# Finer-grained start and finish of the pre-LN GNN kernel: first loads split by tile and chunk, the last output block handled in column pieces

A Trainium2 kernel in raw Bass, reviewed for correctness before it was run.

## The reference

~~~python
import numpy as np
import jax
import jax.numpy as jnp
def _softmax(x, axis=-1):
    return jax.nn.softmax(x, axis=axis)
def _gelu(x):
    return jax.nn.gelu(x, approximate=True)
def _silu(x):
    return jax.nn.silu(x)
def _sigmoid(x):
    return jax.nn.sigmoid(x)
def _layernorm(x, axis=-1, eps=1e-05):
    m = jnp.mean(x, axis=axis, keepdims=True)
    v = jnp.var(x, axis=axis, keepdims=True)
    return (x - m) / jnp.sqrt(v + eps)
def _scatter_add(tgt, idx, src, axis=0):
    return tgt.at[idx].add(src)
def _segment_sum(src, seg, n):
    return jax.ops.segment_sum(src, seg, n)
kernel_name = 'mk_adj_preln_d1_adj_r2_21d00f'
def setup_inputs(seed: int=0):
    np.random.seed(seed)
    _w = jnp.asarray
    def _rec_inputs():
        import jax
        import jax.numpy as jnp
        _gk = jax.random.key(seed)
        x = -0.0002928 + 1 * jax.random.normal(jax.random.fold_in(_gk, 1), (4096, 256), jnp.float32)
        _a = jax.random.bernoulli(jax.random.fold_in(_gk, 2), 0.000488281, (4096, 4096))
        _a = jnp.logical_or(_a, jnp.swapaxes(_a, -1, -2))
        _a = jnp.logical_or(_a, jnp.eye(4096, dtype=bool))
        _af = _a.astype(jnp.float32)
        _af = _af * jax.random.uniform(jax.random.fold_in(_gk, 3), (4096, 4096), jnp.float32, 0.05, 1)
        adj = _af
        return (x, adj)
    x, adj = _rec_inputs()
    def _L0_gnn_setup():
        import jax, jax.numpy as jnp
        import numpy as np
        N_NODES = 4096
        DIM = 256
        key = jax.random.key(seed)
        k1, k2, k3, k4 = jax.random.split(key, 4)
        x = jax.random.normal(k1, (N_NODES, DIM), dtype=jnp.float32)
        adj = jax.random.uniform(k2, (N_NODES, N_NODES), dtype=jnp.float32)
        bound = 1.0 / np.sqrt(DIM)
        W = jax.random.uniform(k3, (DIM, DIM), minval=-bound, maxval=bound, dtype=jnp.float32)
        b = jax.random.uniform(k4, (DIM,), minval=-bound, maxval=bound, dtype=jnp.float32)
        return {'x': x, 'adj': adj, 'W': W, 'b': b}
    _L0_gnn_all = _L0_gnn_setup()
    _L0_gnn_in = {k: v for k, v in _L0_gnn_all.items() if k in ('W', 'b')}
    del _L0_gnn_all
    return {'x': x, 'adj': adj, 'L0_gnn_W': _L0_gnn_in['W'], 'L0_gnn_b': _L0_gnn_in['b']}
def reference(x, adj, L0_gnn_W, L0_gnn_b):
    import jax
    import jax.numpy as jnp
    def _L0_gnn_ref(x, adj, W, b):
        import jax, jax.numpy as jnp
        import numpy as np
        N_NODES = 4096
        DIM = 256
        agg = jnp.matmul(adj, x)
        out = jnp.matmul(agg, W.T) + b
        return jax.nn.relu(out)
    h = jnp.maximum(_layernorm(x, axis=-1), 0.0)
    x = x + _L0_gnn_ref(h, adj, L0_gnn_W, L0_gnn_b)
    return x
_drawn_inputs = setup_inputs
def setup_inputs(seed=0):
    import zlib
    import numpy as np
    out = dict(_drawn_inputs(seed))
    spreads = {}
    factors = {'L0_gnn_b': 2.722}
    for name, (base, spread) in spreads.items():
        noise = np.random.default_rng([zlib.crc32(name.encode()), seed]).standard_normal(out[name].shape)
        drawn = base * np.exp(spread * noise) if base else spread * noise
        out[name] = jnp.asarray(drawn.astype(out[name].dtype))
    for name, factor in factors.items():
        out[name] = (out[name] * factor).astype(out[name].dtype)
    return out
~~~

## The kernel before

This version passed the check below.

~~~python
import concourse.bass as bass
from concourse import mybir
from contextlib import ExitStack
P = 128
def bass_preln_gnn_residual(
    nc: bass.Bass,
    x: bass.AP,
    x_t: bass.AP,
    adj_t: bass.AP,
    w_t: bass.AP,
    b_cols: bass.AP,
    out_t: bass.AP,
):
    fp32 = mybir.dt.float32
    fp32r = mybir.dt.float32r
    ALU = mybir.AluOpType
    ACT = mybir.ActivationFunctionType
    N, D = x.shape
    TILES = N // P
    KB = D // P
    BANK = 512
    CHUNKS = 2
    GW = CHUNKS * BANK
    GROUPS = N // GW
    LAST = GROUPS - 1
    SUMS = KB * CHUNKS
    U = 4
    QUADS = TILES // U
    AHEAD = 2
    EPS = 1e-5
    WARM_UP = 12
    x_v = x.rearrange("(p t) d -> p t d", t=TILES)
    adj_v = adj_t.rearrange("(p t) i -> p t i", t=TILES)
    xt_v = x_t.rearrange("(o p) i -> p o i", p=P)
    out_v = out_t.rearrange("(o p) i -> p o i", p=P)
    wt_v = w_t.rearrange("(k p) o -> p k o", p=P)
    ctx = ExitStack()
    with ctx:
        def sb(name, shape, dt=fp32):
            return ctx.enter_context(nc.sbuf_tensor(name, shape, dt))
        def sem(name):
            return ctx.enter_context(nc.semaphore(name))
        x_sb = sb("x_sb", [P, TILES, D])
        w_sb = sb("w_sb", [P, KB, D])
        w_hi = sb("w_hi", [P, KB, D], fp32r)
        w_lo = sb("w_lo", [P, KB, D], fp32r)
        b_sb = sb("b_sb", [P, KB])
        minus_half = sb("minus_half", [P, 1])
        eps_d = sb("eps_d", [P, 1])
        total = sb("total", [P, U])
        neg_mean = sb("neg_mean", [P, U])
        squares = sb("squares", [P, U, D])
        square_sum = sb("square_sum", [P, U])
        var_d = sb("var_d", [P, U])
        rstd = sb("rstd", [P, U])
        warm = sb("warm", [P, BANK], mybir.dt.bfloat16)
        centred = sb("centred", [P, U, D])
        h_ring = sb("h_ring", [P, U, 2, D], fp32r)
        h_store = sb("h_store", [P, TILES, 2, D])
        adj_in = sb("adj_in", [P, U, GW])
        adj_hi = sb("adj_hi", [P, U, GW], fp32r)
        adj_lo = sb("adj_lo", [P, U, GW], fp32r)
        agg_hi = sb("agg_hi", [P, KB, GW], fp32r)
        agg_lo = sb("agg_lo", [P, KB, GW], fp32r)
        xt_sb = sb("xt_sb", [P, KB, GW])
        out_sb = sb("out_sb", [P, KB, GW])
        banks = [ctx.enter_context(nc.psum_tensor(f"bank{i}", [P, BANK], fp32)) for i in range(2 * SUMS)]
        s_w = sem("w_landed")
        s_b = sem("b_landed")
        s_x0 = sem("first_x_landed")
        s_x = sem("x_landed")
        s_adj = [sem(f"adj_landed{i}") for i in range(U)]
        s_xt = sem("xt_landed")
        s_const = sem("constants_ready")
        s_warm = sem("warm_ready")
        s_whi = sem("w_hi_made")
        s_wlo = sem("w_lo_made")
        s_total = sem("total_made")
        s_mean = sem("neg_mean_made")
        s_square = sem("square_sum_made")
        s_var = sem("var_d_made")
        s_rstd = sem("rstd_made")
        s_centred = sem("centred_made")
        s_hhi = sem("h_hi_made")
        s_hlo = sem("h_lo_made")
        s_hst = [sem(f"h_stored{k}") for k in range(U)]
        s_hring = sem("h_staged")
        s_hi = sem("adj_hi_made")
        s_lo = sem("adj_lo_made")
        s_pe = sem("tiles_summed")
        s_chunk = sem("last_group_chunks_summed")
        s_ahi = sem("agg_hi_made")
        s_alo = sem("agg_lo_made")
        s_prod = sem("w_products_done")
        s_relu = sem("relu_made")
        s_sum = sem("residual_added")
        s_out = sem("out_stored")
        s_last = [sem(f"out_stored_last{i}") for i in range(SUMS)]
        block = ctx.enter_context(nc.Block())
        def bank(g, block_, c):
            return banks[(g % 2) * SUMS + c * KB + block_]
        GROUP_BANKS = [(c, kb) for c in range(CHUNKS) for kb in range(KB)]
        def chunk(c):
            return slice(c * BANK, (c + 1) * BANK)
        @block.sync
        def _(sp):
            def load_x(q, tiles):
                at = bass.ds(q * U + AHEAD, tiles)
                sp.dma_start(x_sb[:, at, :], x_v[:, at, :]).then_inc(s_x, 16)
            def load_adj(g, q, k, fresh):
                if not fresh:
                    sp.wait_ge(s_hi, g * TILES + (q - 1) * U + k + 1)
                    sp.wait_ge(s_lo, g * TILES + (q - 1) * U + k + 1)
                sp.dma_start(adj_in[:, k, :], adj_v[:, bass.ds(q * U + k, 1), g * GW:(g + 1) * GW]
                             ).then_inc(s_adj[k], 16)
            def keep_h(q, k):
                sp.wait_ge(s_hlo, q * U + k + 1)
                sp.dma_start(h_store[:, bass.ds(q * U + k, 1), :, :], h_ring[:, k, :, :].bitcast(fp32)).then_inc(s_hst[k], 16)
            def quad0(q, x_tiles):
                sp.wait_ge(s_x, 16 * q)
                load_x(q, x_tiles)
                for k in range(U):
                    load_adj(0, q, k, False)
                    keep_h(q - 1, k)
            sp.dma_start(x_sb[:, 0:AHEAD, :], x_v[:, 0:AHEAD, :]).then_inc(s_x0, 16)
            load_adj(0, 0, 0, True)
            load_x(0, U)
            for k in range(1, U):
                load_adj(0, 0, k, True)
            with sp.Fori(1, QUADS - 1) as q:
                quad0(q, U)
            quad0(QUADS - 1, U - AHEAD)
            for k in range(U):
                load_adj(1, 0, k, False)
                keep_h(QUADS - 1, k)
            for g in range(1, GROUPS):
                with sp.Fori(1 if g == 1 else 0, QUADS) as q:
                    for k in range(U):
                        load_adj(g, q, k, False)
            for i, (c, o) in enumerate(GROUP_BANKS):
                sp.wait_ge(s_sum, LAST * SUMS + i + 1)
                at = LAST * GW + c * BANK
                sp.dma_start(out_v[:, o, at:at + BANK], out_sb[:, o, chunk(c)]).then_inc(s_last[i], 16)
            for s in s_last:
                sp.wait_ge(s, 16)
            sp.wait_ge(s_out, 16 * LAST)
        @block.gpsimd
        def _(pool):
            nc.gpsimd.memset(minus_half[:], -0.5).then_inc(s_const, 1)
            nc.gpsimd.memset(eps_d[:], D * EPS).then_inc(s_const, 1)
            pool.dma_start(w_sb[:], wt_v).then_inc(s_w, 16)
            pool.dma_start(b_sb[:], b_cols).then_inc(s_b, 16)
            pool.wait_ge(s_const, 2)
            def root(t, k, fresh):
                pool.wait_ge(s_square, t + 1)
                nc.gpsimd.tensor_tensor(var_d[:, k:k + 1], square_sum[:, k:k + 1], eps_d[:],
                                        ALU.add).then_inc(s_var, 1)
                pool.wait_ge(s_var, t + 1)
                if not fresh:
                    pool.wait_ge(s_hlo, t - U + 1)
                nc.gpsimd.tensor_tensor(rstd[:, k:k + 1], var_d[:, k:k + 1], minus_half[:],
                                        ALU.pow).then_inc(s_rstd, 1)
            for t in range(AHEAD):
                root(t, t, True)
            for k in range(U):
                root(k + AHEAD, (k + AHEAD) % U, k + AHEAD < U)
            with pool.Fori(1, QUADS - 1) as q:
                for k in range(U):
                    root(q * U + k + AHEAD, (k + AHEAD) % U, False)
            for t in range(TILES - U + AHEAD, TILES):
                root(t, t % U, False)
            pool.dma_start(xt_sb[:], xt_v[:, :, 0:GW]).then_inc(s_xt, 16)
            for g in range(LAST):
                pool.wait_ge(s_sum, (g + 1) * SUMS)
                pool.dma_start(out_v[:, :, g * GW:(g + 1) * GW], out_sb[:]).then_inc(s_out, 16)
                pool.dma_start(xt_sb[:], xt_v[:, :, (g + 1) * GW:(g + 2) * GW]).then_inc(s_xt, 16)
        @block.vector
        def _(dve):
            def adj_rest(g, q, k):
                dve.wait_ge(s_hi, g * TILES + q * U + k + 1)
                nc.vector.tensor_tensor(adj_lo[:, k, :], adj_in[:, k, :], adj_hi[:, k, :].bitcast(fp32),
                                        ALU.subtract).then_inc(s_lo, 1)
            def add_up(t, k):
                nc.vector.reduce_sum(total[:, k:k + 1], x_sb[:, bass.ds(t, 1), :],
                                     mybir.AxisListType.XY).then_inc(s_total, 1)
            def centre(t, k, fresh):
                dve.wait_ge(s_total, t + 1)
                if not fresh:
                    dve.wait_ge(s_square, t - U + 1)
                nc.vector.tensor_scalar(neg_mean[:, k:k + 1], total[:, k:k + 1], -1.0 / D, None,
                                        ALU.mult).then_inc(s_mean, 1)
                dve.wait_ge(s_mean, t + 1)
                nc.vector.tensor_scalar(centred[:, k, :], x_sb[:, bass.ds(t, 1), :],
                                        neg_mean[:, k:k + 1], 0.0, ALU.add, ALU.max
                                        ).then_inc(s_centred, 1)
            def h_rest(t, k):
                dve.wait_ge(s_hhi, t + 1)
                nc.vector.scalar_tensor_tensor(out=h_ring[:, k, 1, :], in0=centred[:, k, :],
                                               scalar=rstd[:, k:k + 1],
                                               in1=h_ring[:, k, 0, :].bitcast(fp32),
                                               op0=ALU.mult, op1=ALU.subtract).then_inc(s_hlo, 1)
            def quad0(q, first, last):
                for k in range(U):
                    t = q * U + k
                    ka = (k + AHEAD) % U
                    ahead = not (last and k + AHEAD >= U)
                    adj_rest(0, q, k)
                    if ahead:
                        if k == 0:
                            dve.wait_ge(s_x, 16 * (q + 1))
                        add_up(t + AHEAD, ka)
                    h_rest(t, k)
                    if ahead:
                        centre(t + AHEAD, ka, first and k + AHEAD < U)
            nc.vector.memset(warm[:], 0.0).then_inc(s_warm, 1)
            dve.wait_ge(s_x0, 16)
            for t in range(AHEAD):
                add_up(t, t)
                centre(t, t, True)
            quad0(0, True, False)
            with dve.Fori(1, QUADS - 1) as q:
                quad0(q, False, False)
            quad0(QUADS - 1, False, True)
            dve.wait_ge(s_whi, 1)
            nc.vector.scalar_tensor_tensor(out=w_lo[:], in0=w_sb[:], scalar=D ** 0.5,
                                           in1=w_hi[:].bitcast(fp32),
                                           op0=ALU.mult, op1=ALU.subtract).then_inc(s_wlo, 1)
            def sums_rest(g):
                for i, (c, kb) in enumerate(GROUP_BANKS):
                    dve.wait_ge(s_ahi, g * SUMS + i + 1)
                    nc.vector.tensor_tensor(agg_lo[:, kb, chunk(c)], bank(g, kb, c)[:],
                                            agg_hi[:, kb, chunk(c)].bitcast(fp32),
                                            ALU.subtract).then_inc(s_alo, 1)
            def add_residual(g):
                dve.wait_ge(s_xt, 16 * (g + 1))
                for i, (c, o) in enumerate(GROUP_BANKS):
                    dve.wait_ge(s_relu, g * SUMS + i + 1)
                    nc.vector.tensor_tensor(out_sb[:, o, chunk(c)], out_sb[:, o, chunk(c)],
                                            xt_sb[:, o, chunk(c)], ALU.add).then_inc(s_sum, 1)
            for g in range(1, GROUPS):
                for k in range(U):
                    adj_rest(g, 0, k)
                sums_rest(g - 1)
                for k in range(U):
                    adj_rest(g, 1, k)
                add_residual(g - 1)
                with dve.Fori(2, QUADS) as q:
                    for k in range(U):
                        adj_rest(g, q, k)
            sums_rest(LAST)
            add_residual(LAST)
        @block.scalar
        def _(act):
            def adj_rounded(g, q, k, fresh):
                n = g * TILES + q * U + k
                act.wait_ge(s_adj[k], 16 * (g * QUADS + q + 1))
                if not fresh:
                    act.wait_ge(s_pe, n - U + 1)
                nc.scalar.activation(adj_hi[:, k, :], adj_in[:, k, :], ACT.Copy).then_inc(s_hi, 1)
            def square_up(t, k, fresh):
                act.wait_ge(s_mean, t + 1)
                if not fresh:
                    act.wait_ge(s_rstd, t - U + 1)
                nc.scalar.activation(squares[:, k, :], x_sb[:, bass.ds(t, 1), :], ACT.Square,
                                     bias=neg_mean[:, k:k + 1], accum_out=square_sum[:, k:k + 1]
                                     ).then_inc(s_square, 1)
            def h_rounded(q, k, fresh):
                t = q * U + k
                act.wait_ge(s_rstd, t + 1)
                if not fresh:
                    act.wait_ge(s_pe, t - U + 1)
                    act.wait_ge(s_hst[k], 16 * q)
                act.wait_ge(s_centred, t + 1)
                nc.scalar.activation(h_ring[:, k, 0, :], centred[:, k, :],
                                     ACT.Copy, scale=rstd[:, k:k + 1]).then_inc(s_hhi, 1)
            def stage_h(q, k, fresh):
                if fresh:
                    act.wait_ge(s_hst[k], 16 * QUADS)
                nc.scalar.activation(h_ring[:, k, :, :], h_store[:, bass.ds(q * U + k, 1), :, :],
                                     ACT.Copy).then_inc(s_hring, 1)
            def quad0(q, first, last):
                for k in range(U):
                    adj_rounded(0, q, k, first)
                    h_rounded(q, k, first)
                    if not (last and k + 1 == U):
                        square_up(q * U + k + 1, (k + 1) % U, first and k + 1 < U)
            square_up(0, 0, True)
            quad0(0, True, False)
            with act.Fori(1, QUADS - 1) as q:
                quad0(q, False, False)
            quad0(QUADS - 1, False, True)
            act.wait_ge(s_w, 16)
            nc.scalar.activation(w_hi[:], w_sb[:], ACT.Copy, scale=D ** 0.5).then_inc(s_whi, 1)
            def sums_rounded(g):
                if g >= 1:
                    act.wait_ge(s_prod, g * SUMS)
                if g < LAST:
                    act.wait_ge(s_pe, (g + 1) * TILES)
                for i, (c, kb) in enumerate(GROUP_BANKS):
                    if g == LAST:
                        act.wait_ge(s_chunk, c + 1)
                    nc.scalar.activation(agg_hi[:, kb, chunk(c)], bank(g, kb, c)[:], ACT.Copy
                                         ).then_inc(s_ahi, 1)
            def relu_out(g):
                if g >= 1:
                    act.wait_ge(s_out, 16 * g)
                for i, (c, o) in enumerate(GROUP_BANKS):
                    act.wait_ge(s_prod, g * SUMS + i + 1)
                    nc.scalar.activation(out_sb[:, o, chunk(c)], bank(g, o, c)[:],
                                         ACT.Relu, bias=b_sb[:, o:o + 1]).then_inc(s_relu, 1)
            def quad(g, q, fresh):
                for k in range(U):
                    adj_rounded(g, q, k, False)
                    stage_h(q, k, fresh)
            act.wait_ge(s_b, 16)
            for g in range(1, GROUPS):
                quad(g, 0, g == 1)
                sums_rounded(g - 1)
                quad(g, 1, False)
                relu_out(g - 1)
                with act.Fori(2, QUADS) as q:
                    quad(g, q, False)
            sums_rounded(LAST)
            relu_out(LAST)
        @block.tensor
        def _(pe):
            PASSES = ((0, 0), (0, 1), (1, 0))
            adj_parts = (adj_hi, adj_lo)
            def sum_chunks(g, q, k, chunks, start, arrived):
                n = g * TILES + q * U + k
                for kb in range(KB):
                    for hp, ap in PASSES:
                        if kb == 0 and not arrived:
                            if (hp, ap) == (0, 0):
                                if g == 0:
                                    pe.wait_ge(s_hhi, n + 1)
                                else:
                                    pe.wait_ge(s_hring, n - TILES + 1)
                                pe.wait_ge(s_hi, n + 1)
                            elif ap == 1:
                                pe.wait_ge(s_lo, n + 1)
                            elif g == 0:
                                pe.wait_ge(s_hlo, n + 1)
                        for c in chunks:
                            last = nc.tensor.matmul(bank(g, kb, c)[:], h_ring[:, k, hp, kb * P:(kb + 1) * P],
                                                    adj_parts[ap][:, k, chunk(c)],
                                                    start=start and (hp, ap) == (0, 0),
                                                    stop=(hp == 1), skip_group_check=True)
                return last
            def quad(g, q, first):
                for k in range(U):
                    sum_chunks(g, q, k, range(CHUNKS), first and k == 0, False).then_inc(s_pe, 1)
            def last_quad():
                for c in range(CHUNKS):
                    for k in range(U):
                        last = sum_chunks(LAST, QUADS - 1, k, [c], False, c > 0)
                    last.then_inc(s_chunk, 1)
            def w_product(g):
                for c in range(CHUNKS):
                    pe.wait_ge(s_alo, g * SUMS + (c + 1) * KB)
                    for o in range(KB):
                        for kb in range(KB):
                            for wp, ap in PASSES:
                                last = nc.tensor.matmul(bank(g, o, c)[:],
                                                        (w_hi, w_lo)[wp][:, kb, o * P:(o + 1) * P],
                                                        (agg_hi, agg_lo)[ap][:, kb, chunk(c)],
                                                        start=(kb == 0 and (wp, ap) == (0, 0)),
                                                        stop=(kb == KB - 1 and wp == 1))
                        last.then_inc(s_prod, 1)
            pe.wait_ge(s_warm, 1)
            for _ in range(WARM_UP):
                nc.tensor.matmul(bank(1, 0, 0)[:], warm[:, 0:P], warm[:], start=True, stop=True)
            quad(0, 0, True)
            with pe.Fori(1, QUADS) as q:
                quad(0, q, False)
            pe.wait_ge(s_wlo, 1)
            for g in range(1, GROUPS):
                if g >= 2:
                    pe.wait_ge(s_relu, (g - 1) * SUMS)
                quad(g, 0, True)
                w_product(g - 1)
                with pe.Fori(1, QUADS if g < LAST else QUADS - 1) as q:
                    quad(g, q, False)
            last_quad()
            w_product(LAST)
def kernel(x, adj, L0_gnn_W, L0_gnn_b):
    import numpy as np
    import concourse.bacc as bacc
    from concourse.bass_utils import run_bass_kernel_spmd
    x, adj, w, b = (np.asarray(a) for a in (x, adj, L0_gnn_W, L0_gnn_b))
    nodes, features = x.shape
    arrays = {
        "x_dram": np.ascontiguousarray(x),
        "x_t_dram": np.ascontiguousarray(x.T),
        "adj_t_dram": np.ascontiguousarray(adj.T),
        "w_t_dram": np.ascontiguousarray(w.T),
        "b_cols_dram": np.ascontiguousarray(b.reshape(features // P, P).T),
    }
    nc = bacc.Bacc("TRN2", target_bir_lowering=False, num_devices=1)
    args = [nc.dram_tensor(name, a.shape, mybir.dt.from_np(a.dtype), kind="ExternalInput").ap()
            for name, a in arrays.items()]
    out_t = nc.dram_tensor("out_t_dram", (features, nodes), mybir.dt.float32, kind="ExternalOutput").ap()
    bass_preln_gnn_residual(nc, *args, out_t)
    r = run_bass_kernel_spmd(nc, [arrays], core_ids=[0])
    return np.ascontiguousarray(r.results[0]["out_t_dram"].T)
~~~

## The change

The change shortens the head and the tail of the pipeline. The first two x tiles and the two chunks of the first adjacency tile get their own DMAs and semaphores, so that statistics, rounding and the first matmuls start as soon as their own part has landed, and the first quad makes the low half of h earlier on the Vector engine. At the end, the last 512-column output block is computed, passed through ReLU, added to the residual and stored as two 256-column halves, so that the epilogue of the first half overlaps the W product of the second.

~~~diff
--- before.py
+++ after.py
@@ -66,11 +66,12 @@
         out_sb = sb("out_sb", [P, KB, GW])
         banks = [ctx.enter_context(nc.psum_tensor(f"bank{i}", [P, BANK], fp32)) for i in range(2 * SUMS)]
         s_w = sem("w_landed")
         s_b = sem("b_landed")
-        s_x0 = sem("first_x_landed")
+        s_x0 = [sem(f"first_x_landed{t}") for t in range(AHEAD)]
         s_x = sem("x_landed")
         s_adj = [sem(f"adj_landed{i}") for i in range(U)]
+        s_adj0 = [sem(f"first_adj_landed{c}") for c in range(CHUNKS)]
         s_xt = sem("xt_landed")
         s_const = sem("constants_ready")
         s_warm = sem("warm_ready")
         s_whi = sem("w_hi_made")
@@ -85,8 +86,9 @@
         s_hlo = sem("h_lo_made")
         s_hst = [sem(f"h_stored{k}") for k in range(U)]
         s_hring = sem("h_staged")
         s_hi = sem("adj_hi_made")
+        s_hi0 = sem("first_adj_hi_chunks_made")
         s_lo = sem("adj_lo_made")
         s_pe = sem("tiles_summed")
         s_chunk = sem("last_group_chunks_summed")
         s_ahi = sem("agg_hi_made")
@@ -94,15 +96,23 @@
         s_prod = sem("w_products_done")
         s_relu = sem("relu_made")
         s_sum = sem("residual_added")
         s_out = sem("out_stored")
-        s_last = [sem(f"out_stored_last{i}") for i in range(SUMS)]
+        s_last = [sem(f"out_stored_last{i}") for i in range(SUMS + 1)]
         block = ctx.enter_context(nc.Block())
         def bank(g, block_, c):
             return banks[(g % 2) * SUMS + c * KB + block_]
         GROUP_BANKS = [(c, kb) for c in range(CHUNKS) for kb in range(KB)]
         def chunk(c):
             return slice(c * BANK, (c + 1) * BANK)
+        def pieces(g):
+            whole = [(c, o, 0, BANK) for c, o in GROUP_BANKS]
+            if g < LAST:
+                return whole
+            c, o, _, _ = whole.pop()
+            return whole + [(c, o, 0, BANK // 2), (c, o, BANK // 2, BANK)]
+        def within(c, a, b):
+            return slice(c * BANK + a, c * BANK + b)
         @block.sync
         def _(sp):
             def load_x(q, tiles):
                 at = bass.ds(q * U + AHEAD, tiles)
@@ -121,12 +131,16 @@
                 load_x(q, x_tiles)
                 for k in range(U):
                     load_adj(0, q, k, False)
                     keep_h(q - 1, k)
-            sp.dma_start(x_sb[:, 0:AHEAD, :], x_v[:, 0:AHEAD, :]).then_inc(s_x0, 16)
-            load_adj(0, 0, 0, True)
+            for i in range(max(AHEAD, CHUNKS)):
+                if i < AHEAD:
+                    sp.dma_start(x_sb[:, i, :], x_v[:, i, :]).then_inc(s_x0[i], 16)
+                if i < CHUNKS:
+                    sp.dma_start(adj_in[:, 0, chunk(i)], adj_v[:, 0, chunk(i)]).then_inc(s_adj0[i], 16)
+            load_adj(0, 0, 1, True)
             load_x(0, U)
-            for k in range(1, U):
+            for k in range(2, U):
                 load_adj(0, 0, k, True)
             with sp.Fori(1, QUADS - 1) as q:
                 quad0(q, U)
             quad0(QUADS - 1, U - AHEAD)
@@ -136,12 +150,12 @@
             for g in range(1, GROUPS):
                 with sp.Fori(1 if g == 1 else 0, QUADS) as q:
                     for k in range(U):
                         load_adj(g, q, k, False)
-            for i, (c, o) in enumerate(GROUP_BANKS):
+            for i, (c, o, a, b) in enumerate(pieces(LAST)):
                 sp.wait_ge(s_sum, LAST * SUMS + i + 1)
                 at = LAST * GW + c * BANK
-                sp.dma_start(out_v[:, o, at:at + BANK], out_sb[:, o, chunk(c)]).then_inc(s_last[i], 16)
+                sp.dma_start(out_v[:, o, at + a:at + b], out_sb[:, o, within(c, a, b)]).then_inc(s_last[i], 16)
             for s in s_last:
                 sp.wait_ge(s, 16)
             sp.wait_ge(s_out, 16 * LAST)
         @block.gpsimd
@@ -204,18 +218,21 @@
                     t = q * U + k
                     ka = (k + AHEAD) % U
                     ahead = not (last and k + AHEAD >= U)
                     adj_rest(0, q, k)
+                    if first:
+                        h_rest(t, k)
                     if ahead:
                         if k == 0:
                             dve.wait_ge(s_x, 16 * (q + 1))
                         add_up(t + AHEAD, ka)
-                    h_rest(t, k)
+                    if not first:
+                        h_rest(t, k)
                     if ahead:
                         centre(t + AHEAD, ka, first and k + AHEAD < U)
             nc.vector.memset(warm[:], 0.0).then_inc(s_warm, 1)
-            dve.wait_ge(s_x0, 16)
             for t in range(AHEAD):
+                dve.wait_ge(s_x0[t], 16)
                 add_up(t, t)
                 centre(t, t, True)
             quad0(0, True, False)
             with dve.Fori(1, QUADS - 1) as q:
@@ -232,12 +249,13 @@
                                             agg_hi[:, kb, chunk(c)].bitcast(fp32),
                                             ALU.subtract).then_inc(s_alo, 1)
             def add_residual(g):
                 dve.wait_ge(s_xt, 16 * (g + 1))
-                for i, (c, o) in enumerate(GROUP_BANKS):
+                for i, (c, o, a, b) in enumerate(pieces(g)):
+                    cols = within(c, a, b)
                     dve.wait_ge(s_relu, g * SUMS + i + 1)
-                    nc.vector.tensor_tensor(out_sb[:, o, chunk(c)], out_sb[:, o, chunk(c)],
-                                            xt_sb[:, o, chunk(c)], ALU.add).then_inc(s_sum, 1)
+                    nc.vector.tensor_tensor(out_sb[:, o, cols], out_sb[:, o, cols],
+                                            xt_sb[:, o, cols], ALU.add).then_inc(s_sum, 1)
             for g in range(1, GROUPS):
                 for k in range(U):
                     adj_rest(g, 0, k)
                 sums_rest(g - 1)
@@ -252,9 +270,9 @@
         @block.scalar
         def _(act):
             def adj_rounded(g, q, k, fresh):
                 n = g * TILES + q * U + k
-                act.wait_ge(s_adj[k], 16 * (g * QUADS + q + 1))
+                act.wait_ge(s_adj[k], 16 * (g * QUADS + q + (k > 0)))
                 if not fresh:
                     act.wait_ge(s_pe, n - U + 1)
                 nc.scalar.activation(adj_hi[:, k, :], adj_in[:, k, :], ACT.Copy).then_inc(s_hi, 1)
             def square_up(t, k, fresh):
@@ -279,9 +297,15 @@
                 nc.scalar.activation(h_ring[:, k, :, :], h_store[:, bass.ds(q * U + k, 1), :, :],
                                      ACT.Copy).then_inc(s_hring, 1)
             def quad0(q, first, last):
                 for k in range(U):
-                    adj_rounded(0, q, k, first)
+                    if first and k == 0:
+                        for c in range(CHUNKS):
+                            act.wait_ge(s_adj0[c], 16)
+                            done = nc.scalar.activation(adj_hi[:, 0, chunk(c)], adj_in[:, 0, chunk(c)], ACT.Copy)
+                            done.then_inc(s_hi if c == CHUNKS - 1 else s_hi0, 1)
+                    else:
+                        adj_rounded(0, q, k, first)
                     h_rounded(q, k, first)
                     if not (last and k + 1 == U):
                         square_up(q * U + k + 1, (k + 1) % U, first and k + 1 < U)
             square_up(0, 0, True)
@@ -303,11 +327,11 @@
                                          ).then_inc(s_ahi, 1)
             def relu_out(g):
                 if g >= 1:
                     act.wait_ge(s_out, 16 * g)
-                for i, (c, o) in enumerate(GROUP_BANKS):
+                for i, (c, o, a, b) in enumerate(pieces(g)):
                     act.wait_ge(s_prod, g * SUMS + i + 1)
-                    nc.scalar.activation(out_sb[:, o, chunk(c)], bank(g, o, c)[:],
+                    nc.scalar.activation(out_sb[:, o, within(c, a, b)], bank(g, o, c)[:, a:b],
                                          ACT.Relu, bias=b_sb[:, o:o + 1]).then_inc(s_relu, 1)
             def quad(g, q, fresh):
                 for k in range(U):
                     adj_rounded(g, q, k, False)
@@ -327,22 +351,29 @@
             PASSES = ((0, 0), (0, 1), (1, 0))
             adj_parts = (adj_hi, adj_lo)
             def sum_chunks(g, q, k, chunks, start, arrived):
                 n = g * TILES + q * U + k
+                first = g == 0 and start
                 for kb in range(KB):
                     for hp, ap in PASSES:
                         if kb == 0 and not arrived:
                             if (hp, ap) == (0, 0):
                                 if g == 0:
                                     pe.wait_ge(s_hhi, n + 1)
                                 else:
                                     pe.wait_ge(s_hring, n - TILES + 1)
-                                pe.wait_ge(s_hi, n + 1)
+                                if not first:
+                                    pe.wait_ge(s_hi, n + 1)
                             elif ap == 1:
                                 pe.wait_ge(s_lo, n + 1)
                             elif g == 0:
                                 pe.wait_ge(s_hlo, n + 1)
                         for c in chunks:
+                            if first and kb == 0 and (hp, ap) == (0, 0):
+                                if c < CHUNKS - 1:
+                                    pe.wait_ge(s_hi0, c + 1)
+                                else:
+                                    pe.wait_ge(s_hi, 1)
                             last = nc.tensor.matmul(bank(g, kb, c)[:], h_ring[:, k, hp, kb * P:(kb + 1) * P],
                                                     adj_parts[ap][:, k, chunk(c)],
                                                     start=start and (hp, ap) == (0, 0),
                                                     stop=(hp == 1), skip_group_check=True)
@@ -355,19 +386,18 @@
                     for k in range(U):
                         last = sum_chunks(LAST, QUADS - 1, k, [c], False, c > 0)
                     last.then_inc(s_chunk, 1)
             def w_product(g):
-                for c in range(CHUNKS):
+                for c, o, a, b in pieces(g):
                     pe.wait_ge(s_alo, g * SUMS + (c + 1) * KB)
-                    for o in range(KB):
-                        for kb in range(KB):
-                            for wp, ap in PASSES:
-                                last = nc.tensor.matmul(bank(g, o, c)[:],
-                                                        (w_hi, w_lo)[wp][:, kb, o * P:(o + 1) * P],
-                                                        (agg_hi, agg_lo)[ap][:, kb, chunk(c)],
-                                                        start=(kb == 0 and (wp, ap) == (0, 0)),
-                                                        stop=(kb == KB - 1 and wp == 1))
-                        last.then_inc(s_prod, 1)
+                    for kb in range(KB):
+                        for wp, ap in PASSES:
+                            last = nc.tensor.matmul(bank(g, o, c)[:, a:b],
+                                                    (w_hi, w_lo)[wp][:, kb, o * P:(o + 1) * P],
+                                                    (agg_hi, agg_lo)[ap][:, kb, within(c, a, b)],
+                                                    start=(kb == 0 and (wp, ap) == (0, 0)),
+                                                    stop=(kb == KB - 1 and wp == 1))
+                    last.then_inc(s_prod, 1)
             pe.wait_ge(s_warm, 1)
             for _ in range(WARM_UP):
                 nc.tensor.matmul(bank(1, 0, 0)[:], warm[:, 0:P], warm[:], start=True, stop=True)
             quad(0, 0, True)
~~~

## The check

The check is the build for the chip, then a run in the instruction-level simulator with its race detector on. The run must end, and the outputs must be finite and agree with the reference within bounds. The ways it can end:

A. it passes
B. a data race: two accesses to the same memory (SBUF, PSUM or DRAM) that nothing orders, a PSUM bank conflict among them
C. a semaphore race: a wait that different increments can meet, or an increment or clear that is not ordered with a wait and can change what the wait sees
D. deadlock or hang: instructions wait on each other for ever, whether the build finds the cycle, the simulator stops, or the run times out
E. NaN or inf turns up in an output or on the way
F. wrong values: finite, but they differ from the reference by more than the check allows
G. a read of memory that was never written or still holds another tile's data, or an access out of bounds
H. the build refuses the kernel: no space, an operand or instruction that the hardware rules do not allow, or a check of the builder such as low-precision accumulation
I. the chip stops the program with an error

## The review, before the run

Constants: TILES=32, U=4, QUADS=8, GROUPS=4, LAST=3, SUMS=4, KB=CHUNKS=AHEAD=2.

**Adjacency counts.** Slot 0's first load now signals `s_adj0`, so `s_adj[0]` runs one load behind the others.
- `16 * (g * QUADS + q + (k > 0))` gives 16 at g=0, q=1, k=0, which is that slot's first counted load.
- At g=1, q=0 it gives 128 for k=0 (seven loads from q=1..7, plus one) and 144 for k=1 (eight plus one). Both match.
- Adding a bool to the loop expression should act as adding an integer.

**First adjacency tile.** ACT waits `s_adj0[c]`, rounds each chunk, and signals `s_hi0` and then `s_hi`.
- PE waits `s_hi0 >= 1` before its c=0 matmul and `s_hi >= 1` before c=1. `first` is true only for g=0, q=0, k=0.
- DVE's `adj_rest(0, 0, 0)` reads all of `adj_hi[:, 0, :]` after `s_hi >= 1` alone. Chunk 0 is therefore covered only because ACT finishes in order. ScalarE's queue is strict FIFO, so this should hold. It is a weaker link than the old code had on ACT.
- The refill of `adj_in[:, 0]` waits `s_hi` and `s_lo`, and rests on the same ordering.

**First x tiles.** DVE waits `s_x0[t]` before each `add_up`. ACT's `square_up` inherits this through `s_mean`. Safe.

**Moved `h_rest`, checked for deadlock.**
- `h_rest(0)` needs `s_hhi` 1, which needs `square_up(0)`, `root(0)` and `centre(0)`. All of them precede it.
- `square_up(2)` needs `centre(2)`, which follows `h_rest(0)`. ACT issues `h_rounded(0)` and `h_rounded(1)` before `square_up(2)`.
- Tiles 3 to 5 follow the same pattern. No cycle.

**Tail counts.** `pieces(3)` has five entries.
- `s_prod`, `s_relu` and `s_sum` run from 12 to 17. The waits `g * SUMS + i + 1` are 13 to 17, and there are five `s_last` semaphores.
- Earlier groups still have four pieces, so `s_prod >= 12`, `s_relu >= 8` and the Pool's `s_sum` waits keep their meaning.
- `within` and the output offsets `at + a:at + b` are consistent.

**PSUM accumulation.** The second half's `start=True` clears the written-bits of the whole bank but leaves the data. The first half's group has already reached its `stop`, so its values survive. Numerics are unchanged.

**PSUM bank sharing: the place that deserves the least trust.** The last two pieces are (1, 1, 0, 256) and (1, 1, 256, 512). Both live in `bank(3, 1, 1)`, which is `banks[7]`, on all 128 partitions.
- PE raises `s_prod` to 16 after the first half. It then goes straight on to six matmuls into `bank(g, o, c)[:, 256:512]`. Its only wait is `s_alo >= 16`, which is already met.
- ACT wakes on `s_prod >= 16` and runs the ReLU from `bank(g, o, c)[:, 0:256]`.
- Nothing orders that read with the six writes. No semaphore makes PE wait for `s_relu` 16, and ACT does not wait for `s_prod` 17 before reading.
- Six 256-column matmuls take at least about 0.64 µs warm (256 / 2.4 GHz each). The ACT read falls inside that span.

The columns are disjoint, so an address comparison sees no overlap. The Trainium skill's PSUM page says two engines on the same bank and quadrant collide even at disjoint columns, and that it must be guarded by bank.

The old kernel always kept this separation. PE moved to another bank before ACT read a finished one, and it waited on `s_alo` for both banks of a chunk before reusing them. This is the first place where one bank is written by PE while ACT reads it. A detector that works per bank must report it. One that works by byte would let the kernel through with correct values.

A repair would give the second half a free bank from the other parity. After `relu_out(2)` the even-group banks are idle.

Chances: A 0.32, B 0.59, C 0.02, D 0.02, E 0.01, F 0.01, G 0.01, H 0.01, I 0.01.

Forecast: B

## The result

The version failed with a data race.

~~~text
PsumBankConflict: PSUM bank conflict (core 0): Activation READ(bank7) and the earlier PE WRITE(bank7) both use PSUM bank 7, partitions 0-31, and nothing orders them: the earlier instruction is PE instruction #1650 and engine Activation is only synchronized with PE instructions through #1644. Two engines may not access one 2048-byte PSUM bank within the same 32-partition quadrant at the same time, reads included and whether or not their bytes overlap (here partitions 0-127 on PE and 0-127 on Activation): the bank is one single-ported RAM per partition and the hardware does not arbitrate. On trn2 the NEFF runs to completion and NRT reports TRAINIUM_NC_ERROR_TYPE_PSUM_COLLISION (NRT_EXEC_COMPLETED_WITH_ERR, code 1004), a colliding read can return corrupted data and a colliding Activation or DVE write is mostly dropped; measured for every pairing of a PE write, an Activation read or write and a DVE read or write in one block, clean across quadrants and across banks. Order the two with a semaphore wait, or put them on different banks. (neuron-cc's scheduler fences such pairs, in a pass concourse does not run; Tile serializes the accesses to each PSUM bank.)
Prior Instruction I-2201 :  PE Matmult out=[dt.float32@bank7_set+256:[[512, 128], [1, 256]]] in=[dt.float32r@agg_hi_set+1792:[[2048, 128], [1, 256]], dt.float32r@w_lo_set+384:[[512, 128], [1, 128]]] start_tensor_calc=False stop_tensor_calc=True tile_size=(128, 128) tile_position=(0, 0)  update:S[w_products_done]++1
Current Instruction I-1421 : ACT Activation wait:S[w_products_done]>=16 out=[dt.float32@out_sb_set+1536:[[2048, 128], [1, 256]]] in=[dt.float32@bank7_set:[[512, 128], [1, 256]], dt.float32@b_sb_set+1:[[2, 128], [1, 1]], 1, 0] func=ActivationFunctionType.Relu  update:S[relu_made]++1
~~~

## The repair

A later version passed the same check. Against the failing version:

~~~diff
--- before.py
+++ after.py
@@ -112,6 +112,8 @@
             return whole + [(c, o, 0, BANK // 2), (c, o, BANK // 2, BANK)]
         def within(c, a, b):
             return slice(c * BANK + a, c * BANK + b)
+        def product(g, c, o, a, b):
+            return bank(g if a == 0 else g + 1, o, c)[:, a:b]
         @block.sync
         def _(sp):
             def load_x(q, tiles):
@@ -330,7 +332,7 @@
                     act.wait_ge(s_out, 16 * g)
                 for i, (c, o, a, b) in enumerate(pieces(g)):
                     act.wait_ge(s_prod, g * SUMS + i + 1)
-                    nc.scalar.activation(out_sb[:, o, within(c, a, b)], bank(g, o, c)[:, a:b],
+                    nc.scalar.activation(out_sb[:, o, within(c, a, b)], product(g, c, o, a, b),
                                          ACT.Relu, bias=b_sb[:, o:o + 1]).then_inc(s_relu, 1)
             def quad(g, q, fresh):
                 for k in range(U):
@@ -389,9 +391,11 @@
             def w_product(g):
                 for c, o, a, b in pieces(g):
                     pe.wait_ge(s_alo, g * SUMS + (c + 1) * KB)
+                    if a > 0:
+                        pe.wait_ge(s_relu, g * SUMS)
                     for kb in range(KB):
                         for wp, ap in PASSES:
-                            last = nc.tensor.matmul(bank(g, o, c)[:, a:b],
+                            last = nc.tensor.matmul(product(g, c, o, a, b),
                                                     (w_hi, w_lo)[wp][:, kb, o * P:(o + 1) * P],
                                                     (agg_hi, agg_lo)[ap][:, kb, within(c, a, b)],
                                                     start=(kb == 0 and (wp, ap) == (0, 0)),
~~~

## Which parts matter

Each of these was run through the same check:

- only the part of the repair at lines 115 to 115 (from `@block.sync`) of the failing version: failed with a data race, as before
- the repair without its part at lines 333 to 333 (from `nc.scalar.activation(out_sb[:, o, within(c, a, b)], bank(g, o, c)[:, a`) of the failing version: gave wrong values ("output 0 (4096, 256): relative error 7.273e-02 (under 2e-2 is asked for); farthest at (3979, 194): 0.10093771666288376 for 5.198609828948975")
- the repair without its part at lines 392 to 394 (from `for kb in range(KB):`) of the failing version: failed with a data race, as before

## Why

**The fault.** For the last group, `pieces(LAST)` replaces the last whole block with `(c, o, 0, BANK // 2), (c, o, BANK // 2, BANK)`. Both pieces have c = 1 and o = 1. With g = 3, `bank(g, o, c)` gives `banks[1 * 4 + 1 * 2 + 1]`, which is `bank7`, for both.

On the PE, `w_product(3)` runs six matmuls (KB = 2 times three passes) into `bank(g, o, c)[:, a:b]` for each piece. Group 3 starts with `s_prod` at 12, so the fourth piece (columns 0 to 255) raises it to 16. For the fifth piece the only wait is `pe.wait_ge(s_alo, g * SUMS + (c + 1) * KB)`, which is 16 again and already met. The PE therefore goes straight on to columns 256 to 511 of the same bank.

On ACT, `relu_out(3)` waits `s_prod >= 16` for the fourth piece and reads columns 0 to 255 of `bank7`. That wait orders the read after the PE's work through the fourth piece, and nothing orders it against the fifth.

The tool's numbers agree. ACT is "only synchronized with PE instructions through #1644", and the conflicting write is #1650, exactly six matmuls later. Its matmul reads from `agg_hi_set+1792` = 1024 + 512 + 256, so kb = 1, c = 1, a = 256. Its weights start at `w_lo_set+384` = 256 + 128, so kb = 1, o = 1. It is the fifth piece's last matmul. The columns are disjoint, but the checker compares bank and quadrant, as the Trainium skill's PSUM page requires.

In the version before, a block's only `s_prod` increment came after all its matmuls, and the PE's next matmuls went to another bank.

**The repair.** `product` sends a piece with a > 0 to `bank(g + 1, o, c)`, here `banks[3]`. The PE writes it there and ACT reads it there. While ACT reads `bank7`, the PE is writing bank 3, so the conflict is cured and not merely hidden.

The runs of parts show that both users must change.
- The helper at line 115 alone changes nothing, because nothing calls it: data race as before.
- Without the PE part (lines 392 to 394), the second half still goes to `bank7`, and the race is back.
- Without the ACT part (line 333), there is no race report but the values are wrong. ACT then reads columns 256 to 511 of `bank7`, where the group's aggregate still lies, since the first half's `start` clears written-bits and not data. The reported point (3979, 194) fits: 3979 − 3072 = 907 is chunk 1, column 395, and feature 194 is in block 1.

**The added wait.** Bank 3 was last read by the ReLU of group 2's fourth piece, which raises `s_relu` to 12. `pe.wait_ge(s_relu, g * SUMS)` is 12, so it names that reader. The code already seems to give this order: DVE waits `s_relu >= 12` in `add_residual(2)` before its later `sums_rest(LAST)` raises `s_alo` to 16, and the PE waits for that 16. The runs remove the wait only together with the new target, so whether it is needed is not settled (removing it alone: not run).

**Not involved.** The repair leaves alone the split first loads, `s_x0`, `s_adj0`, `s_hi0`, the moved `h_rest`, the `s_adj` count with `(k > 0)`, the residual and store pieces, and the check passes with them.

## On a chip

Yes, harm is likely on a chip if the two accesses overlap in time. The Trainium skill's PSUM page and the tool message say that a TensorE write and a ScalarE read in one bank and quadrant are not arbitrated, even at disjoint columns: the run ends with code 1004 and the ReLU may read corrupted values. Nothing shown ran this kernel on hardware.

## The review in hindsight

The forecast was right, and so was its place. The deciding step was to map both half pieces to `banks[7]` and then look for an order in each direction: "No semaphore makes PE wait for `s_relu` 16, and ACT does not wait for `s_prod` 17 before reading." The tool's #1644 is the last instruction before the six matmuls counted there, and #1650 is the last of the six.

The review did not stop at the disjoint columns or at the correct accumulation flags; it applied the rule per bank. The 0.32 left for a pass rested on a detector that might compare bytes, which the tool message rules out.

Its suggested repair, a bank of the other parity, is the one that later passed. Its "weaker link", DVE reading both adjacency chunks after `s_hi` alone, caused no report in the version that passed.

## What to carry to other kernels

When a PSUM block is cut into column pieces so that its evacuation overlaps the next piece's matmuls, compute the bank index of each piece. Disjoint columns do not separate two engines that use the same bank and 32-partition quadrant, so check for each read and write by different engines that they use different banks or that a semaphore orders them. When a piece moves to another bank, move its reader too and check who last used that bank; changing only the writer here removed the race and gave wrong values.
